# First full raw-Bass kernel for the AdaLN-conditioned low-rank layer followed by the fp8-quantised FFN, with hand-placed semaphores and re-used SBUF and PSUM

A Trainium2 kernel in raw Bass, reviewed for correctness before it was run.

## The reference

~~~python
import numpy as np
import jax
import jax.numpy as jnp
def _softmax(x, axis=-1):
    return jax.nn.softmax(x, axis=axis)
def _gelu(x):
    return jax.nn.gelu(x, approximate=True)
def _silu(x):
    return jax.nn.silu(x)
def _sigmoid(x):
    return jax.nn.sigmoid(x)
def _layernorm(x, axis=-1, eps=1e-05):
    m = jnp.mean(x, axis=axis, keepdims=True)
    v = jnp.var(x, axis=axis, keepdims=True)
    return (x - m) / jnp.sqrt(v + eps)
def _scatter_add(tgt, idx, src, axis=0):
    return tgt.at[idx].add(src)
def _segment_sum(src, seg, n):
    return jax.ops.segment_sum(src, seg, n)
kernel_name = 'mk_adaln_ffn_d1_seqx_r2_b68b1d'
def setup_inputs(seed: int=0):
    np.random.seed(seed)
    _w = jnp.asarray
    def _rec_inputs():
        import jax
        import jax.numpy as jnp
        _rk = jax.random.key(seed)
        x = -0.0002928 + 1 * jax.random.normal(jax.random.fold_in(_rk, 1), (8, 1024, 512), jnp.float32)
        _lenS = 1024 - jax.random.randint(jax.random.fold_in(_rk, 7), (8,), 0, max(1, 1024 // 4) + 1, jnp.int32)
        _lenS2 = 1024 - jax.random.randint(jax.random.fold_in(_rk, 8), (8,), 0, max(1, 1024 // 4) + 1, jnp.int32)
        cond_1024 = -0.00356592 + 0.997978 * jax.random.normal(jax.random.fold_in(_rk, 11), (8, 512), jnp.float32)
        return (x, cond_1024)
    x, cond_1024 = _rec_inputs()
    def _L0_cond_setup():
        import jax, jax.numpy as jnp
        import numpy as np
        B, T, D = (128, 32, 512)
        ADA, INTER, RANK = (512, 512, 8)
        LN_EPS = 1e-05
        def _layernorm(x, g, b):
            mu = jnp.mean(x, axis=-1, keepdims=True)
            var = jnp.var(x, axis=-1, keepdims=True)
            return (x - mu) * jax.lax.rsqrt(var + LN_EPS) * g + b
        key = jax.random.key(seed)
        ks = jax.random.split(key, 9)
        return {'x': jax.random.normal(ks[0], (B, T, D), dtype=jnp.float32), 'ada_emb': jax.random.normal(ks[1], (B, ADA), dtype=jnp.float32), 'base_layer': jax.random.normal(ks[2], (D, D), dtype=jnp.float32), 'w1': jax.random.normal(ks[3], (ADA, INTER), dtype=jnp.float32) * 0.02, 'b1': jnp.zeros((INTER,), dtype=jnp.float32), 'w2': jax.random.normal(ks[4], (INTER, 2 * D * RANK), dtype=jnp.float32) * 0.02, 'b2': jnp.zeros((2 * D * RANK,), dtype=jnp.float32), 'ln_g': jnp.ones((ADA,), dtype=jnp.float32), 'ln_b': jnp.zeros((ADA,), dtype=jnp.float32)}
    _L0_cond_all = _L0_cond_setup()
    _L0_cond_in = {k: v for k, v in _L0_cond_all.items() if k in ('base_layer', 'w1', 'b1', 'w2', 'b2', 'ln_g', 'ln_b')}
    del _L0_cond_all
    def _L0_ffn_setup():
        import jax, jax.numpy as jnp
        import numpy as np
        FP8_MAX = 448.0
        def quant_fp8(x):
            amax = jnp.max(jnp.abs(x)).astype(jnp.float32)
            scale = jnp.minimum(FP8_MAX / jnp.maximum(amax, 1e-12), FP8_MAX)
            x_fp8 = jnp.clip(x * scale, -FP8_MAX, FP8_MAX).astype(jnp.float8_e4m3fn)
            return (x_fp8, 1.0 / scale)
        key = jax.random.key(seed)
        k1, k2, k3 = jax.random.split(key, 3)
        B, S, IN, OUT = (4, 4096, 512, 512)
        input = jax.random.normal(k1, (B, S, IN), dtype=jnp.float32)
        bound = 1.0 / np.sqrt(IN)
        weight = jax.random.uniform(k2, (OUT, IN), dtype=jnp.float32, minval=-bound, maxval=bound)
        bias = jax.random.uniform(k3, (OUT,), dtype=jnp.float32, minval=-bound, maxval=bound)
        return {'input': input, 'weight': weight, 'bias': bias}
    _L0_ffn_all = _L0_ffn_setup()
    _L0_ffn_in = {k: v for k, v in _L0_ffn_all.items() if k in ('weight', 'bias')}
    del _L0_ffn_all
    return {'x': x, 'cond_1024': cond_1024, 'L0_cond_base_layer': _L0_cond_in['base_layer'], 'L0_cond_w1': _L0_cond_in['w1'], 'L0_cond_b1': _L0_cond_in['b1'], 'L0_cond_w2': _L0_cond_in['w2'], 'L0_cond_b2': _L0_cond_in['b2'], 'L0_cond_ln_g': _L0_cond_in['ln_g'], 'L0_cond_ln_b': _L0_cond_in['ln_b'], 'L0_ffn_weight': _L0_ffn_in['weight'], 'L0_ffn_bias': _L0_ffn_in['bias']}
def reference(x, cond_1024, L0_cond_base_layer, L0_cond_w1, L0_cond_b1, L0_cond_w2, L0_cond_b2, L0_cond_ln_g, L0_cond_ln_b, L0_ffn_weight, L0_ffn_bias):
    import jax
    import jax.numpy as jnp
    def _L0_cond_ref(x, ada_emb, base_layer, w1, b1, w2, b2, ln_g, ln_b):
        import jax, jax.numpy as jnp
        import numpy as np
        B, T, D = (128, 32, 512)
        ADA, INTER, RANK = (512, 512, 8)
        LN_EPS = 1e-05
        def _layernorm(x, g, b):
            mu = jnp.mean(x, axis=-1, keepdims=True)
            var = jnp.var(x, axis=-1, keepdims=True)
            return (x - mu) * jax.lax.rsqrt(var + LN_EPS) * g + b
        b, t, d = x.shape
        ae = _layernorm(ada_emb, ln_g, ln_b)
        h = jax.nn.gelu(ae @ w1 + b1, approximate=False)
        xw = h @ w2 + b2
        x_a, x_b = jnp.split(xw, 2, axis=-1)
        x_a = x_a.reshape(b, d, RANK)
        x_b = x_b.reshape(b, d, RANK)
        layer = base_layer[None, :, :] + jnp.einsum('bdr,bkr->bdk', x_a, x_b)
        out = jnp.einsum('btc,bco->bto', x, layer)
        return x + out
    def _L0_ffn_ref(input, weight, bias):
        import jax, jax.numpy as jnp
        import numpy as np
        FP8_MAX = 448.0
        def quant_fp8(x):
            amax = jnp.max(jnp.abs(x)).astype(jnp.float32)
            scale = jnp.minimum(FP8_MAX / jnp.maximum(amax, 1e-12), FP8_MAX)
            x_fp8 = jnp.clip(x * scale, -FP8_MAX, FP8_MAX).astype(jnp.float8_e4m3fn)
            return (x_fp8, 1.0 / scale)
        prev_shape = input.shape
        x2d = input.reshape(-1, weight.shape[1])
        w_fp8, w_scale = quant_fp8(weight)
        x_fp8, x_scale = quant_fp8(x2d)
        acc = jnp.matmul(x_fp8.astype(jnp.float32), w_fp8.astype(jnp.float32).T)
        out2d = (acc * (x_scale * w_scale) + bias).astype(jnp.bfloat16)
        out = out2d.reshape(*prev_shape[:-1], weight.shape[0]).astype(input.dtype)
        return out
    x = x + _L0_ffn_ref(_L0_cond_ref(x, cond_1024, L0_cond_base_layer, L0_cond_w1, L0_cond_b1, L0_cond_w2, L0_cond_b2, L0_cond_ln_g, L0_cond_ln_b), L0_ffn_weight, L0_ffn_bias)
    return x
_drawn_inputs = setup_inputs
def setup_inputs(seed=0):
    import zlib
    import numpy as np
    out = dict(_drawn_inputs(seed))
    spreads = {'L0_cond_b1': (0.0, 0.1),
     'L0_cond_b2': (0.0, 0.1),
     'L0_cond_ln_g': (1.0, 0.2),
     'L0_cond_ln_b': (0.0, 0.385)}
    factors = {'L0_ffn_bias': 29.165}
    for name, (base, spread) in spreads.items():
        noise = np.random.default_rng([zlib.crc32(name.encode()), seed]).standard_normal(out[name].shape)
        drawn = base * np.exp(spread * noise) if base else spread * noise
        out[name] = jnp.asarray(drawn.astype(out[name].dtype))
    for name, factor in factors.items():
        out[name] = (out[name] * factor).astype(out[name].dtype)
    return out
~~~

## The kernel

A first version; none has passed the check yet.

The kernel holds all eight batches in one SBUF tensor `y`, stages `w2` slices there first, and builds each batch's 512x512 layer from rank-8 factors. It keeps near-fp32 precision on fp32r matmuls by splitting every operand into high and low parts. It then takes a global maximum of y and rounds y and the weight to fp8 steps by integer arithmetic on bf16 bit patterns. Last come the exact bf16 FFN product and the add of the reloaded x. SP, ACT, DVE and PE run as a software pipeline over batches, ordered by counting semaphores, and ACT, DVE and PE loop with `Fori`.

~~~python
import concourse.bass as bass
from concourse import mybir
from contextlib import ExitStack
B, T, D = 8, 1024, 512
RANK = 8
P = 128
KC = D // P
N = 512
HALVES = T // N
CHUNK = KC * N
SIDES = 2
SLICES = SIDES * RANK
BR = B * RANK
LN_EPS = 1e-5
FP8_MAX = 448.0
HALF_STEP = 8.0
KEEP_MASK = -16
TO_SMALLEST_STEP = 1.5 * 2.0 ** (23 - 9)
def adaln_ffn(nc, x, cond, base, w1, b1, w2, b2, ln_g, ln_b, w, bias, out):
    f32, f32r, bf16, i16 = mybir.dt.float32, mybir.dt.float32r, mybir.dt.bfloat16, mybir.dt.int16
    ALU, ACT, AX = mybir.AluOpType, mybir.ActivationFunctionType, mybir.AxisListType
    LAST = B - 1
    ctx = ExitStack()
    with ctx:
        def sb(name, shape, dt, scope=ctx):
            return scope.enter_context(nc.sbuf_tensor(name, shape, dt))
        def sem(name):
            return ctx.enter_context(nc.semaphore(name))
        y = sb("y", [P, B, KC, T], f32)
        w_q = sb("w_q", [P, KC, D], bf16)
        ident = sb("ident", [P, P], f32)
        ones_row = sb("ones_row", [1, P], f32)
        rank_mask2 = sb("rank_mask2", [P, 2, B], f32)
        rank_mask = sb("rank_mask", [P, B], f32)
        b1_col = sb("b1_col", [P, KC], f32)
        g_col = sb("g_col", [P, KC], f32)
        lb_col = sb("lb_col", [P, KC], f32)
        bias_col = sb("bias_col", [P, KC], f32)
        tile_max = sb("tile_max", [P, 2 * B * HALVES], f32)
        part_max = sb("part_max", [P, 1], f32)
        w_part_max = sb("w_part_max", [P, 1], f32)
        w_max = sb("w_max", [P, 1], f32)
        all_max = sb("all_max", [1, 1], f32)
        sc = sb("sc", [P, 10], f32)
        w_scale, w_unscale, y_scale, unscale = (sc[:, n:n + 1] for n in (2, 3, 6, 8))
        ln_stats = sb("ln_stats", [B, nc.vector.BN_STATS_DIM], f32)
        ln_mv = sb("ln_mv", [B, nc.vector.BN_AGGR_DIM], f32)
        ln_s = sb("ln_s", [B, 3], f32)
        ae_t = sb("ae_t", [P, KC, B], f32)
        h_t = sb("h_t", [P, KC, B], f32)
        h_hi = sb("h_hi", [P, KC, B], f32r)
        w1_sb = y[:, LAST, 0:2, :].rearrange("p a (k n) -> p (a k) n", n=D)
        cond_sb = y[0:B, LAST, 2, 0:D]
        ae = y[0:B, LAST, 2, D:2 * D]
        early = ExitStack()
        with early:
            h_spread = sb("h_spread", [P, KC, RANK, P], f32r, early)
            b2_sb = sb("b2_sb", [BR, SIDES, D], f32, early)
            low_half = sb("low_half", [BR, D], f32, early)
            factor = sb("factor", [BR, D], f32, early)
        mid = ExitStack()
        with mid:
            layer_hi = sb("layer_hi", [P, KC, D], f32r, mid)
            layer_lo = sb("layer_lo", [P, KC, D], f32r, mid)
            layer_sum = [sb(f"layer_sum{g}", [P, KC, D // 2], f32, mid) for g in range(2)]
            base_sb = sb("base_sb", [P, KC, D], f32, mid)
            a_parts = sb("a_parts", [P, D], f32r, mid)
            b_hi = sb("b_hi", [P, D], f32r, mid)
            b_lo = sb("b_lo", [P, D], f32r, mid)
            a_own = sb("a_own", [P, D], f32r, mid)
            part_hi = [sb(f"part_hi{n}", [P, KC, N], f32r, mid) for n in range(2)]
            part_lo = [sb(f"part_lo{n}", [P, KC, N], f32r, mid) for n in range(2)]
        late = ExitStack()
        with late:
            resid1 = sb("resid1", [P, KC, T], f32, late)
            resid0 = sb("resid0", [P, KC, T], f32, late)
            sb("gap", [P, 4 * D], f32, late)
            y_q = [sb(f"y_q{n}", [P, KC, T], bf16, late) for n in range(2)]
            pattern = sb("pattern", [P, 2, 2 * T], i16, late)
            ffn = [sb(f"ffn{j}", [P, T], bf16, late) for j in range(KC)]
        ps = ctx.enter_context(nc.psum_tensor("ps", [P, 8, N], f32))
        ps_t, ps_h, ps_x = ps[:, 0, :], ps[:, 1, :], 4
        ps_bcast, ps_row = ps[:, 6, 0:1], ps[0:1, 7, 0:P]
        small_in = sem("small_in")
        w1_in = sem("w1_in")
        b2_in = sem("b2_in")
        base_in = sem("base_in")
        w_in = sem("w_in")
        w2_in = [sem(f"w2_in{n}") for n in range(4)]
        x_in = [sem(f"x_in{n}") for n in range(2)]
        resid_in = [sem(f"resid_in{n}") for n in range(2)]
        consts = sem("consts")
        own = sem("own")
        ln_var = sem("ln_var")
        ln_std = sem("ln_std")
        ae_ready = sem("ae_ready")
        ae_moved = sem("ae_moved")
        ae_t_ready = sem("ae_t_ready")
        h_sum = sem("h_sum")
        h_ready = sem("h_ready")
        spread_ready = sem("spread_ready")
        w2_hi = sem("w2_hi")
        w2_lo = sem("w2_lo")
        w2_used = sem("w2_used")
        low_ready = sem("low_ready")
        factor_read = sem("factor_read")
        b_ready = sem("b_ready")
        b_copied = sem("b_copied")
        base_ready = sem("base_ready")
        own_ready = sem("own_ready")
        layer_mm = sem("layer_mm")
        layer_summed = sem("layer_summed")
        layer_hi_ready = sem("layer_hi_ready")
        layer_lo_ready = sem("layer_lo_ready")
        x_hi = sem("x_hi")
        x_lo = sem("x_lo")
        y_mm = sem("y_mm")
        y_kept = sem("y_kept")
        y_maxed = sem("y_maxed")
        wait_carrier = sem("wait_carrier")
        w_part_ready = sem("w_part_ready")
        w_max_ready = sem("w_max_ready")
        w_steps = sem("w_steps")
        w_q_ready = sem("w_q_ready")
        max_steps = sem("max_steps")
        part_max_ready = sem("part_max_ready")
        max_row = sem("max_row")
        all_max_ready = sem("all_max_ready")
        max_bcast = sem("max_bcast")
        scale_ready = sem("scale_ready")
        unscale_ready = sem("unscale_ready")
        y_scaled = sem("y_scaled")
        q_rounded = sem("q_rounded")
        q_cut = sem("q_cut")
        q_ready = sem("q_ready")
        ffn_mm = sem("ffn_mm")
        ffn_ready = sem("ffn_ready")
        added = sem("added")
        stored = sem("stored")
        def high_half(ap):
            return ap.bitcast(i16).rearrange("p k (n two) -> p k n two", two=2)[:, :, :, 1]
        def w2_slice(n):
            return y[:, n // 2, 2 * (n % 2):2 * (n % 2) + 2, :].rearrange("p a (k n) -> p (a k) n", n=N)
        w_stage = y[:, LAST, 0:2, :]
        w_pattern = y[:, LAST, 2:3, :].rearrange("p a n -> p (a n)").bitcast(i16).rearrange("p (k n) -> p k n", k=2)
        def resid(b, first):
            return (resid0, resid1)[b] if first else y[:, b - 2, :, :]
        block = ctx.enter_context(nc.Block())
        @block.sync
        def _(sp):
            for dst, src in ((cond_sb, cond), (g_col[:, :], ln_g), (lb_col[:, :], ln_b),
                             (b1_col[:, :], b1), (bias_col[:, :], bias)):
                sp.dma_start(dst, src).then_inc(small_in, 16)
            sp.dma_start(w1_sb, w1).then_inc(w1_in, 16)
            for n in range(4):
                sp.dma_start(w2_slice(n), w2[n]).then_inc(w2_in[n], 16)
            for b in range(B):
                sp.dma_start(b2_sb[RANK * b:RANK * (b + 1), :, :], b2).then_inc(b2_in, 16)
            for n in range(4, SLICES):
                sp.wait_ge(w2_in[n % 4], 16 * (n // 4))
                if n == SLICES - 2:
                    sp.wait_ge(h_sum, KC)
                sp.dma_start(w2_slice(n), w2[n]).then_inc(w2_in[n % 4], 16)
            sp.dma_start(base_sb[:, :, :], base).then_inc(base_in, 16)
            def load_x(b, par, before):
                sp.wait_ge(w2_hi, 2 * b + 2)
                sp.wait_ge(w2_lo, 2 * b + 2)
                if before is not None:
                    sp.wait_ge(x_in[par], before)
                sp.dma_start(y[:, b, :, :], x[b]).then_inc(x_in[par], 16)
            load_x(0, 0, None)
            load_x(1, 1, None)
            sp.wait_ge(w2_hi, SLICES)
            sp.wait_ge(w2_lo, SLICES)
            sp.dma_start(w_stage, w).then_inc(w_in, 16)
            for b in range(2, B):
                if b == LAST:
                    sp.wait_ge(w_q_ready, 1)
                load_x(b, b % 2, 16 * (b // 2))
            sp.wait_ge(layer_hi_ready, 2 * B)
            sp.wait_ge(layer_lo_ready, 2 * B)
            sp.dma_start(resid0[:, :, :], x[0]).then_inc(resid_in[0], 16)
            sp.wait_ge(y_mm, 4 * B)
            sp.dma_start(resid1[:, :, :], x[1]).then_inc(resid_in[1], 16)
            def batch(b, par, first, more):
                if more:
                    sp.wait_ge(q_rounded, 2 * b + 2)
                    sp.wait_ge(resid_in[par], 16 * (b // 2 + 1))
                    sp.dma_start(y[:, b, :, :], x[b + 2]).then_inc(resid_in[par], 16)
                for h in range(2):
                    sp.wait_ge(added, 4 * b + 2 * h + 2)
                    sp.dma_start(out[b, :, 2 * h:2 * h + 2, :], resid(b, first)[:, 2 * h:2 * h + 2, :]).then_inc(stored, 16)
            batch(0, 0, True, True)
            batch(1, 1, True, True)
            for b in range(2, B):
                batch(b, b % 2, False, b + 2 < B)
            sp.wait_ge(stored, 16 * 2 * B)
        @block.gpsimd
        def _(pool):
            pool.memset(ident[:, :], 0.0).then_inc(consts, 1)
            pool.memset(rank_mask2[:, :, :], 1.0).then_inc(consts, 1)
            pool.memset(ones_row[:, :], 1.0).then_inc(consts, 1)
            pool.wait_ge(consts, 3)
            pool.affine_select(out=ident[:, :], in_=ident[:, :], compare_op=ALU.not_equal, fill=1.0, base=0,
                               pattern=[[-1, P]], channel_multiplier=1).then_inc(consts, 1)
            pool.affine_select(out=rank_mask2[:, :, :], in_=rank_mask2[:, :, :], compare_op=ALU.is_ge, fill=0.0,
                               base=0, pattern=[[-BR, 2], [-RANK, B]], channel_multiplier=1).then_inc(consts, 1)
            pool.wait_ge(consts, 5)
            pool.affine_select(out=rank_mask2[:, :, :], in_=rank_mask2[:, :, :], compare_op=ALU.is_ge, fill=0.0,
                               base=RANK - 1, pattern=[[BR, 2], [RANK, B]], channel_multiplier=-1).then_inc(consts, 1)
            pool.wait_ge(w_part_ready, 1)
            pool.partition_all_reduce(w_max[:, :], w_part_max[:, :], P, bass.bass_isa.ReduceOp.max)\
                .then_inc(w_max_ready, 1)
        @block.scalar
        def _(act):
            act.wait_ge(ln_var, 1)
            act.activation(ln_s[:, 1:2], ln_s[:, 0:1], ACT.Sqrt).then_inc(ln_std, 1)
            for m in range(KC):
                act.wait_ge(h_sum, KC)
                act.activation(h_t[:, m, :], ps_h[:, B * m:B * (m + 1)], ACT.Gelu,
                               bias=b1_col[:, m:m + 1]).then_inc(h_ready, 1)
            def split_w2(i, n):
                act.wait_ge(w2_in[n], 16 * i + 16)
                if isinstance(i, int) and i == 0 and n < 2:
                    pass
                else:
                    act.wait_ge(w2_used, 4 * i + n - 1)
                act.activation(part_hi[n % 2][:, :, :],
                               y[:, 2 * i + n // 2, 2 * (n % 2):2 * (n % 2) + 2, :].rearrange("p a (k n) -> p (a k) n", n=N),
                               ACT.Copy).then_inc(w2_hi, 1)
            def move_low(s):
                act.wait_ge(w2_used, RANK * (s + 1))
                if s == 1:
                    act.wait_ge(factor_read, 1)
                act.activation(low_half[:, :], ps[BR:P, ps_x + s, :], ACT.Copy).then_inc(low_ready, 1)
            def split_x(b, h, par):
                if isinstance(b, int) and b == 0:
                    act.wait_ge(w2_used, SLICES - 1 + h)
                else:
                    act.wait_ge(y_mm, 4 * b + 2 * h - 2)
                act.wait_ge(x_in[par], 16 * ((b + 2 - par) // 2) if isinstance(b, int) else 8 * (b - par) + 16)
                act.activation(part_hi[h][:, :, :], y[:, b, :, N * h:N * (h + 1)], ACT.Copy).then_inc(x_hi, 1)
            def keep_y(b, h, g, first_bank, waited=False):
                if not waited:
                    act.wait_ge(y_mm, 4 * b + 2 * h + g + 1)
                    if not isinstance(b, int):
                        act.sem_inc(wait_carrier, 1)
                bank = first_bank + 2 * g
                act.activation(y[:, b, 2 * g:2 * g + 2, N * h:N * (h + 1)], ps[:, bank:bank + 2, :],
                               ACT.Copy).then_inc(y_kept, 1)
            def split_layer(b, g):
                act.wait_ge(layer_summed, 2 * b + g + 1)
                if not (isinstance(b, int) and b == 0):
                    act.wait_ge(y_mm, 4 * b - 1 + g)
                act.activation(layer_hi[:, :, D // 2 * g:D // 2 * (g + 1)], layer_sum[g][:, :, :],
                               ACT.Copy).then_inc(layer_hi_ready, 1)
            def batch(b, par, last=False):
                split_x(b, 1, par)
                keep_y(b, 0, 0, 4 * par)
                if not last:
                    split_x(b + 1, 0, 1 - par)
                keep_y(b, 0, 1, 4 * par, waited=not last)
                for g in range(2):
                    if not last:
                        split_layer(b + 1, g)
                    keep_y(b, 1, g, 4 * (1 - par if last else par), waited=not last)
            for n in range(4):
                split_w2(0, n)
            with act.Fori(1, 3) as i:
                for n in range(4):
                    split_w2(i, n)
            move_low(0)
            for n in range(4):
                split_w2(3, n)
            split_x(0, 0, 0)
            move_low(1)
            act.wait_ge(b_ready, 1)
            act.activation(b_hi[BR:P, :], b_hi[0:BR, :].bitcast(f32), ACT.Copy).then_inc(b_copied, 1)
            act.wait_ge(b_ready, 2)
            act.activation(b_lo[BR:P, :], b_lo[0:BR, :].bitcast(f32), ACT.Copy).then_inc(b_copied, 1)
            for g in range(2):
                split_layer(0, g)
            batch(0, 0)
            with act.Fori(0, (B - 2) // 2) as i:
                batch(2 * i + 1, 1)
                batch(2 * i + 2, 0)
            batch(LAST, LAST % 2, last=True)
            def scale_y(b, h):
                act.activation(y[:, b, 2 * h:2 * h + 2, :], y[:, b, 2 * h:2 * h + 2, :], ACT.Copy,
                               scale=y_scale).then_inc(y_scaled, 1)
            def finish_ffn(b, j):
                act.wait_ge(ffn_mm, 4 * b + j + 1)
                if not (isinstance(b, int) and b == 0):
                    act.wait_ge(added, 4 * b + j - 3)
                act.activation(ffn[j][:, :], ps[:, 2 * j:2 * j + 2, :].rearrange("p a n -> p (a n)"), ACT.Identity,
                               bias=bias_col[:, j:j + 1], scale=unscale).then_inc(ffn_ready, 1)
            act.wait_ge(scale_ready, 1)
            act.wait_ge(y_kept, 4 * B)
            for h in range(2):
                scale_y(0, h)
            act.wait_ge(unscale_ready, 1)
            def second(b, last=False):
                for h in range(2):
                    if not last:
                        scale_y(b + 1, h)
                    finish_ffn(b, 2 * h)
                    finish_ffn(b, 2 * h + 1)
            second(0)
            with act.Fori(0, (B - 2) // 2) as i:
                second(2 * i + 1)
                second(2 * i + 2)
            second(LAST, last=True)
        @block.vector
        def _(dve):
            count = [0]
            def then(instruction):
                count[0] += 1
                instruction.then_inc(own, 1)
                dve.wait_ge(own, count[0])
            dve.wait_ge(small_in, 16 * 5)
            then(dve.bn_stats(out=ln_stats[:, :], in_=cond_sb))
            then(dve.bn_aggr(out=ln_mv[:, :], in_=ln_stats[:, :]))
            dve.tensor_scalar(ln_s[:, 0:1], ln_mv[:, 1:2], LN_EPS, None, ALU.add).then_inc(ln_var, 1)
            dve.wait_ge(ln_std, 1)
            then(dve.reciprocal(ln_s[:, 2:3], ln_s[:, 1:2]))
            dve.tensor_scalar(ae, cond_sb, ln_mv[:, 0:1], ln_s[:, 2:3], ALU.subtract, ALU.mult)\
                .then_inc(ae_ready, 1)
            for k in range(KC):
                dve.wait_ge(ae_moved, KC)
                dve.tensor_scalar(ae_t[:, k, :], ps_t[:, B * k:B * (k + 1)], g_col[:, k:k + 1], lb_col[:, k:k + 1],
                                  ALU.mult, ALU.add).then_inc(ae_t_ready, 1)
            then(dve.memset(h_spread[:, :, :, :].bitcast(f32), 0.0))
            dve.wait_ge(h_ready, KC)
            then(dve.tensor_copy(h_hi[:, :, :], h_t[:, :, :]))
            for r in range(RANK):
                dve.tensor_copy(h_spread[:, :, r, r:BR:RANK], h_hi[:, :, :].bitcast(f32))
                last = dve.tensor_tensor(h_spread[:, :, r, BR + r:P:RANK], h_t[:, :, :], h_hi[:, :, :].bitcast(f32),
                                         ALU.subtract)
            last.then_inc(spread_ready, 1)
            dve.wait_ge(consts, 6)
            dve.tensor_tensor(rank_mask[:, :], rank_mask2[:, 0, :], rank_mask2[:, 1, :], ALU.add).then_inc(own, 1)
            count[0] += 1
            def split_w2(i, n):
                dve.wait_ge(w2_hi, 4 * i + n + 1)
                dve.tensor_tensor(part_lo[n % 2][:, :, :],
                                  y[:, 2 * i + n // 2, 2 * (n % 2):2 * (n % 2) + 2, :].rearrange("p a (k n) -> p (a k) n", n=N),
                                  part_hi[n % 2][:, :, :].bitcast(f32), ALU.subtract).then_inc(w2_lo, 1)
            def sum_factor(s):
                dve.wait_ge(low_ready, s + 1)
                dve.tensor_tensor(factor[:, :], ps[0:BR, ps_x + s, :], low_half[:, :], ALU.add).then_inc(factor_read, 1)
                dve.wait_ge(factor_read, s + 1)
                if s == 0:
                    dve.wait_ge(b2_in, 16 * B)
                then(dve.tensor_tensor(factor[:, :], factor[:, :], b2_sb[:, s, :], ALU.add))
            def own_rows(b):
                dve.tensor_scalar(a_own[:, :], a_parts[:, :].bitcast(f32), rank_mask[:, b:b + 1] if isinstance(b, int)
                                  else rank_mask[:, bass.ds(b, 1)], None, ALU.mult).then_inc(own_ready, 1)
            def split_x(b, h):
                dve.wait_ge(x_hi, 2 * b + h + 1)
                dve.tensor_tensor(part_lo[h][:, :, :], y[:, b, :, N * h:N * (h + 1)],
                                  part_hi[h][:, :, :].bitcast(f32), ALU.subtract).then_inc(x_lo, 1)
            def sum_layer(b, first_bank):
                for g in range(2):
                    dve.wait_ge(layer_mm, 2 * b + g + 1)
                    if not (isinstance(b, int) and b == 0):
                        dve.wait_ge(layer_hi_ready, 2 * b + g - 1)
                    bank = first_bank + 2 * g
                    dve.tensor_tensor(layer_sum[g][:, :, :], ps[:, bank:bank + 2, :].rearrange("p a (c n) -> p (a c) n", c=2),
                                      base_sb[:, :, D // 2 * g:D // 2 * (g + 1)],
                                      ALU.add).then_inc(layer_summed, 1)
            def split_layer(b, g):
                dve.wait_ge(layer_hi_ready, 2 * b + g + 1)
                dve.tensor_tensor(layer_lo[:, :, D // 2 * g:D // 2 * (g + 1)], layer_sum[g][:, :, :],
                                  layer_hi[:, :, D // 2 * g:D // 2 * (g + 1)].bitcast(f32), ALU.subtract)\
                    .then_inc(layer_lo_ready, 1)
            def max_y(b, h, g):
                dve.wait_ge(y_kept, 4 * b + 2 * h + g + 1)
                at = 4 * b + 2 * h + g
                dve.tensor_reduce(tile_max[:, at:at + 1] if isinstance(b, int) else tile_max[:, bass.ds(at, 1)],
                                  y[:, b, 2 * g:2 * g + 2, N * h:N * (h + 1)], AX.XY, ALU.max,
                                  apply_absolute_value=True).then_inc(y_maxed, 1)
            def batch(b, par, last=False):
                if not last:
                    own_rows(b + 1)
                split_x(b, 1)
                for g in range(2):
                    max_y(b, 0, g)
                if not last:
                    sum_layer(b + 1, 4 * (1 - par))
                    split_x(b + 1, 0)
                for g in range(2):
                    if not last:
                        split_layer(b + 1, g)
                    max_y(b, 1, g)
            for n in range(4):
                split_w2(0, n)
            with dve.Fori(1, 3) as i:
                for n in range(4):
                    split_w2(i, n)
            sum_factor(0)
            then(dve.tensor_copy(a_parts[0:BR, :], factor[:, :]))
            then(dve.tensor_tensor(a_parts[BR:P, :], factor[:, :], a_parts[0:BR, :].bitcast(f32), ALU.subtract))
            own_rows(0)
            for n in range(4):
                split_w2(3, n)
            dve.wait_ge(base_in, 16)
            for k in range(KC):
                last = dve.tensor_tensor(base_sb[:, k, P * k:P * (k + 1)], base_sb[:, k, P * k:P * (k + 1)],
                                         ident[:, :], ALU.add)
            last.then_inc(base_ready, 1)
            split_x(0, 0)
            sum_factor(1)
            dve.tensor_copy(b_hi[0:BR, :], factor[:, :]).then_inc(b_ready, 1)
            dve.wait_ge(b_ready, 1)
            dve.tensor_tensor(b_lo[0:BR, :], factor[:, :], b_hi[0:BR, :].bitcast(f32), ALU.subtract)\
                .then_inc(b_ready, 1)
            dve.wait_ge(base_ready, 1)
            sum_layer(0, 4)
            for g in range(2):
                split_layer(0, g)
            batch(0, 0)
            step = [0]
            def w_then(instruction):
                step[0] += 1
                instruction.then_inc(w_steps, 1)
                dve.wait_ge(w_steps, step[0])
            dve.wait_ge(w_in, 16)
            dve.tensor_reduce(w_part_max[:, :], w_stage, AX.XY, ALU.max, apply_absolute_value=True)\
                .then_inc(w_part_ready, 1)
            dve.wait_ge(w_max_ready, 1)
            w_then(dve.tensor_scalar(sc[:, 0:1], w_max[:, :], 1e-12, None, ALU.max))
            w_then(dve.reciprocal(sc[:, 1:2], sc[:, 0:1]))
            w_then(dve.tensor_scalar(w_scale, sc[:, 1:2], FP8_MAX, FP8_MAX, ALU.mult, ALU.min))
            w_then(dve.reciprocal(w_unscale, w_scale))
            w_then(dve.tensor_scalar(w_stage, w_stage, w_scale, None, ALU.mult))
            w_then(dve.tensor_scalar(w_pattern, high_half(w_stage), HALF_STEP, None, ALU.add))
            w_then(dve.tensor_scalar(w_pattern, w_pattern, KEEP_MASK, None, ALU.bitwise_and))
            dve.tensor_scalar(w_q[:, :, :].rearrange("p (a k) n -> p a (k n)", a=2), w_pattern.bitcast(bf16),
                              TO_SMALLEST_STEP, TO_SMALLEST_STEP, ALU.add, ALU.subtract).then_inc(w_q_ready, 1)
            with dve.Fori(0, (B - 2) // 2) as i:
                batch(2 * i + 1, 1)
                batch(2 * i + 2, 0)
            batch(LAST, LAST % 2, last=True)
            dve.wait_ge(y_maxed, 4 * B)
            dve.tensor_reduce(part_max[:, :], tile_max[:, :], AX.X, ALU.max).then_inc(part_max_ready, 1)
            dve.wait_ge(max_row, 1)
            dve.tensor_reduce(all_max[:, :], ps_row, AX.X, ALU.max).then_inc(all_max_ready, 1)
            dve.wait_ge(max_bcast, 1)
            dve.tensor_scalar(sc[:, 4:5], ps_bcast, 1e-12, None, ALU.max).then_inc(max_steps, 1)
            dve.wait_ge(max_steps, 1)
            dve.reciprocal(sc[:, 5:6], sc[:, 4:5]).then_inc(max_steps, 1)
            dve.wait_ge(max_steps, 2)
            dve.tensor_scalar(y_scale, sc[:, 5:6], FP8_MAX, FP8_MAX, ALU.mult, ALU.min).then_inc(scale_ready, 1)
            dve.wait_ge(scale_ready, 1)
            dve.reciprocal(sc[:, 7:8], y_scale).then_inc(max_steps, 1)
            dve.wait_ge(max_steps, 3)
            dve.tensor_scalar(unscale, sc[:, 7:8], w_unscale, None, ALU.mult).then_inc(unscale_ready, 1)
            def round_up(b, h):
                dve.wait_ge(y_scaled, 2 * b + h + 1)
                dve.tensor_scalar(pattern[:, h, :].rearrange("p (k n) -> p k n", k=2), high_half(y[:, b, 2 * h:2 * h + 2, :]), HALF_STEP, None,
                                  ALU.add).then_inc(q_rounded, 1)
            def cut(b, h):
                dve.wait_ge(q_rounded, 2 * b + h + 1)
                dve.tensor_scalar(pattern[:, h, :], pattern[:, h, :], KEEP_MASK, None, ALU.bitwise_and)\
                    .then_inc(q_cut, 1)
            def small_steps(b, h, par):
                dve.wait_ge(q_cut, 2 * b + h + 1)
                if h == 0 and not (isinstance(b, int) and b < 2):
                    dve.wait_ge(ffn_mm, 4 * b - 4)
                dve.tensor_scalar(y_q[par][:, 2 * h:2 * h + 2, :].rearrange("p k n -> p (k n)"),
                                  pattern[:, h, :].bitcast(bf16), TO_SMALLEST_STEP, TO_SMALLEST_STEP,
                                  ALU.add, ALU.subtract).then_inc(q_ready, 1)
            def add_x(b, j, par, first):
                if j == 0:
                    dve.wait_ge(resid_in[par], 16 * (b // 2 + 1) if isinstance(b, int) else 8 * (b - par) + 16)
                dve.wait_ge(ffn_ready, 4 * b + j + 1)
                at = resid(b, first)[:, j, :]
                dve.tensor_tensor(at, at, ffn[j][:, :], ALU.add).then_inc(added, 1)
            def second(b, par, first=False, last=False):
                for h in range(2):
                    if not last:
                        round_up(b + 1, h)
                        cut(b + 1, h)
                        small_steps(b + 1, h, 1 - par)
                    add_x(b, 2 * h, par, first)
                    add_x(b, 2 * h + 1, par, first)
            for h in range(2):
                round_up(0, h)
                cut(0, h)
                small_steps(0, h, 0)
            second(0, 0, first=True)
            second(1, 1, first=True)
            with dve.Fori(0, (B - 4) // 2) as i:
                second(2 * i + 2, 0)
                second(2 * i + 3, 1)
            second(LAST - 1, (LAST - 1) % 2)
            second(LAST, LAST % 2, last=True)
        @block.tensor
        def _(pe):
            pe.wait_ge(consts, 6)
            pe.wait_ge(ae_ready, 1)
            for k in range(KC):
                pe.matmul(ps_t[:, B * k:B * (k + 1)], y[0:B, LAST, 2, D + P * k:D + P * (k + 1)], ident[0:B, 0:B],
                          start=True, stop=True).then_inc(ae_moved, 1)
            pe.wait_ge(w1_in, 16)
            pe.wait_ge(ae_t_ready, KC)
            for m in range(KC):
                for k in range(KC):
                    last = pe.matmul(ps_h[:, B * m:B * (m + 1)], y[:, LAST, k // 2, D * (k % 2) + P * m:D * (k % 2) + P * (m + 1)], ae_t[:, k, :],
                                     start=(k == 0), stop=(k == KC - 1))
                last.then_inc(h_sum, 1)
            pe.wait_ge(spread_ready, 1)
            with pe.Fori(0, SIDES) as s:
                for r in range(RANK):
                    pe.wait_ge(w2_lo, RANK * s + r + 1)
                    for k in range(KC):
                        for part in (part_hi, part_lo):
                            last = pe.matmul(ps[:, ps_x + s, :], h_spread[:, k, r, :], part[r % 2][:, k, :],
                                             start=(r == 0 and k == 0 and part is part_hi),
                                             stop=(r == RANK - 1 and k == KC - 1 and part is part_lo))
                    last.then_inc(w2_used, 1)
            def layer(b, first_bank):
                pe.wait_ge(own_ready, b + 1)
                for g in range(2):
                    if not (isinstance(b, int) and b < 2):
                        pe.wait_ge(y_kept, 4 * b - 5 + g)
                    cols = slice(D // 2 * g, D // 2 * (g + 1))
                    for c in range(KC):
                        at = ps[:, first_bank + 2 * g + c // 2, D // 2 * (c % 2):D // 2 * (c % 2 + 1)]
                        pe.matmul(at, a_own[:, P * c:P * (c + 1)], b_hi[:, cols], start=True, stop=False)
                        last = pe.matmul(at, a_own[:, P * c:P * (c + 1)], b_lo[:, cols], start=False, stop=True)
                    last.then_inc(layer_mm, 1)
            def x_layer(b, h, first_bank, last_tile=False):
                pe.wait_ge(x_lo, 2 * b + h + 1)
                for g in range(2):
                    if h == 0:
                        pe.wait_ge(layer_lo_ready, 2 * b + g + 1)
                    else:
                        pe.wait_ge(y_kept, 4 * b - 2 + g + 1 if last_tile else 4 * b + g + 1)
                    for m in range(2):
                        c = 2 * g + m
                        for k in range(KC):
                            w_hi = layer_hi[:, k, P * c:P * (c + 1)]
                            w_lo = layer_lo[:, k, P * c:P * (c + 1)]
                            for w_part, x_part in ((w_hi, part_hi), (w_hi, part_lo), (w_lo, part_hi)):
                                last = pe.matmul(ps[:, first_bank + c, :], w_part, x_part[h][:, k, :],
                                                 start=(k == 0 and w_part is w_hi and x_part is part_hi),
                                                 stop=(k == KC - 1 and w_part is w_lo))
                    last.then_inc(y_mm, 1)
            def batch(b, par, last=False):
                x_layer(b, 0, 4 * par)
                if not last:
                    layer(b + 1, 4 * (1 - par))
                x_layer(b, 1, 4 * (1 - par if last else par), last_tile=last)
            pe.wait_ge(b_copied, 2)
            layer(0, 4)
            batch(0, 0)
            with pe.Fori(0, (B - 2) // 2) as i:
                batch(2 * i + 1, 1)
                batch(2 * i + 2, 0)
            batch(LAST, LAST % 2, last=True)
            pe.wait_ge(part_max_ready, 1)
            pe.wait_ge(y_kept, 4 * B)
            pe.matmul(ps_row, part_max[:, :], ident[:, :], start=True, stop=True).then_inc(max_row, 1)
            pe.wait_ge(all_max_ready, 1)
            pe.matmul(ps_bcast, ones_row[:, :], all_max[:, :], start=True, stop=True).then_inc(max_bcast, 1)
            def ffn_product(b, par, j, ks):
                for k in ks:
                    for h in range(HALVES):
                        last = pe.matmul(ps[:, 2 * j + h, :], w_q[:, k, P * j:P * (j + 1)],
                                         y_q[par][:, k, N * h:N * (h + 1)], start=(k == 0), stop=(k == KC - 1))
                return last
            pe.wait_ge(w_q_ready, 1)
            pe.wait_ge(scale_ready, 1)
            for h in range(2):
                pe.wait_ge(q_ready, h + 1)
                for j in range(KC):
                    last = ffn_product(0, 0, j, range(2 * h, 2 * h + 2))
                    if h == 1:
                        last.then_inc(ffn_mm, 1)
            def second(b, par):
                pe.wait_ge(q_ready, 2 * b + 2)
                for j in range(KC):
                    pe.wait_ge(ffn_ready, 4 * b + j - 3)
                    ffn_product(b, par, j, range(KC)).then_inc(ffn_mm, 1)
            with pe.Fori(0, (B - 2) // 2) as i:
                second(2 * i + 1, 1)
                second(2 * i + 2, 0)
            second(LAST, LAST % 2)
def kernel(x, cond_1024, L0_cond_base_layer, L0_cond_w1, L0_cond_b1, L0_cond_w2, L0_cond_b2, L0_cond_ln_g,
           L0_cond_ln_b, L0_ffn_weight, L0_ffn_bias):
    import numpy as np
    import concourse.bacc as bacc
    from concourse.bass_utils import run_bass_kernel_spmd
    def rows(a):
        a = np.asarray(a)
        return a.reshape(KC, P, -1).transpose(1, 0, 2)
    def column(a):
        return np.asarray(a).reshape(KC, P).T
    w2 = np.asarray(L0_cond_w2)
    b2 = np.asarray(L0_cond_b2)
    arrays = {
        "x": np.asarray(x).reshape(B, T, KC, P).transpose(0, 3, 2, 1),
        "cond": np.asarray(cond_1024),
        "base": rows(L0_cond_base_layer),
        "w1": rows(L0_cond_w1),
        "b1": column(L0_cond_b1),
        "w2": w2.reshape(KC, P, SIDES, D, RANK).transpose(2, 4, 1, 0, 3).reshape(SLICES, P, KC, D),
        "b2": b2.reshape(SIDES, D, RANK).transpose(2, 0, 1),
        "ln_g": column(L0_cond_ln_g),
        "ln_b": column(L0_cond_ln_b),
        "w": rows(np.asarray(L0_ffn_weight).T),
        "bias": column(L0_ffn_bias),
    }
    arrays = {f"in_{k}": np.ascontiguousarray(v) for k, v in arrays.items()}
    nc = bacc.Bacc("TRN2", target_bir_lowering=False, num_devices=1)
    args = [nc.dram_tensor(k, v.shape, mybir.dt.from_np(v.dtype), kind="ExternalInput").ap()
            for k, v in arrays.items()]
    out = nc.dram_tensor("out", (B, P, KC, T), mybir.dt.float32, kind="ExternalOutput").ap()
    adaln_ffn(nc, *args, out)
    got = run_bass_kernel_spmd(nc, [arrays], core_ids=[0]).results[0]["out"]
    return np.ascontiguousarray(got.transpose(0, 3, 2, 1).reshape(B, T, D))
~~~

## The check

The check is the build for the chip, then a run in the instruction-level simulator with its race detector on. The run must end, and the outputs must be finite and agree with the reference within bounds. The ways it can end:

A. it passes
B. a data race: two accesses to the same memory (SBUF, PSUM or DRAM) that nothing orders, a PSUM bank conflict among them
C. a semaphore race: a wait that different increments can meet, or an increment or clear that is not ordered with a wait and can change what the wait sees
D. deadlock or hang: instructions wait on each other for ever, whether the build finds the cycle, the simulator stops, or the run times out
E. NaN or inf turns up in an output or on the way
F. wrong values: finite, but they differ from the reference by more than the check allows
G. a read of memory that was never written or still holds another tile's data, or an access out of bounds
H. the build refuses the kernel: no space, an operand or instruction that the hardware rules do not allow, or a check of the builder such as low-precision accumulation
I. the chip stops the program with an error

## The review, before the run

**SBUF space and overlays.** `y` takes 128 KiB, `w_q` 4 KiB, the small tensors about 2 KiB and `mid` 72 KiB. That is 206 KiB of roughly 208 usable, which is tight but fits.
- `early` ends at 24 KiB, so it overlays only `layer_hi`, `layer_lo` and `layer_sum`. Those are first written behind `layer_mm`, and PE reaches `layer(0, 4)` only after `b_copied` is 2. By then `h_spread`, `b2_sb`, `low_half` and `factor` are dead.
- `resid0` covers `layer_sum` and `base_sb`; it waits for `layer_hi_ready` and `layer_lo_ready` at 16.
- `resid1` covers `layer_hi` and `layer_lo`; it waits for `y_mm` at 32.
- `y_q`, `pattern` and `ffn` cover the part buffers. They are written only behind `max_bcast`, after all x matmuls.

**w2 pipeline.** Slice s=4i+n waits `w2_used >= s-1`, so slice s-2 has left the double buffer. DVE follows through `w2_hi` and PE through `w2_lo`. Slices 14 and 15 overwrite w1, cond and `ae`, and SP waits `h_sum` at 4 first. `load_x(b)` waits both counters at 2b+2. Safe.

**Part and layer buffers.** `split_x` waits `y_mm >= 4b+2h-2`, the end of `x_layer(b-1,h)`. `split_layer` waits `4b-1+g`, the end of that column half. The `waited=True` copies need 4b+2 and 4b+3+g, exactly what the preceding split waited for. `own_rows(b+1)` follows DVE's own wait on `layer_mm` 2b+2, so `a_own` is free.

**PSUM banks.** `layer(b)` re-uses the banks of `x_layer(b-2,1)` and waits `y_kept >= 4b-5+g`, which is that copy's count. Half 1 waits `4b+g+1`. The last tile moves to banks 0–3 and waits `4b-2+g+1`, the copy of batch 6. `start=True` on a neighbouring column group clears only written bits of a finished group (the Trainium skill, PSUM page), so the data stands. The first FFN product opens eight groups in eight separate banks.

**Second phase.** `y_q[par]` is re-used after `ffn_mm >= 4b-4`, all of batch b-2. `ffn[j]` is re-used after `added >= 4b+j-3`, and its banks after `ffn_ready >= 4b+j-3`. x[b+2] enters `y[:, b]` after `q_rounded >= 2b+2`, the last read. `resid_in` climbs 16 to 64 per parity, and the loop form `8*(b-par)+16` gives 32 for b=2 and b=3. Loop ranges agree: batches 1–6 inside, 7 outside; DVE's second phase loops 2–5 with 0, 1, 6 and 7 written out.

**Semaphores and deadlock.** Each `w2_in`, `x_in` and `resid_in` has one DMA in flight. `small_in`, `b2_in` and `stored` are waited only at their totals. Compute counters have one incrementing engine each. SP's wait on `w_q_ready` blocks x[7] and what SP issues behind it, none of which is needed earlier. No cycle found. Same-engine DVE read-after-write is covered by waits such as those on `own`, `w_steps`, `factor_read`, `b_ready`, `base_ready`, `y_maxed`, `max_steps`, `scale_ready`, `q_rounded` and `q_cut`.

**Numerics.** Adding 8 and masking with -16 keeps three mantissa bits, half up; exact ties are rare. 1.5·2^14 has an fp32 step of 2^-9, the e4m3 subnormal step. A scaled maximum slightly over 448 rounds back to 448, because the next boundary is 464. The weight scale clamps to 448 as in the reference. `base_sb` plus identity supplies the x residual inside the layer.

**Layouts.** `h_spread` places high parts in rows 8b+r and low parts in 64+8b+r. `rank_mask` selects both bands. The w1, x and layer chunk indices agree with the host transposes.

**Doubtful.**
- `sp.dma_start(w_stage, w)` pairs [128,2,1024] with [128,4,512]. The bytes agree per partition, but this is the one DMA whose shapes differ. It deserves the least trust, as a builder may insist on equal shapes.
- `high_half(y[:, b, ...])` bitcasts fp32 to int16 at a register-held index, so the offset must be rescaled.
- `h_spread` is zeroed through an fp32 view and then feeds fp32r matmuls.

All three are builder questions; no ordering fault was found.

A 0.61, B 0.06, C 0.02, D 0.04, E 0.02, F 0.08, G 0.02, H 0.14, I 0.01

Forecast: A

## The result

The version passed the check.

## Why

The run shows that the version passes. It does not show which waits were necessary. The reasons below come from counting in the code, and every slip named is not run.

**PSUM banks 0–7 between PE, ACT and DVE.** `layer(b + 1, 4 * (1 - par))` writes the banks that `x_layer(b-1, 1)` filled. Its wait, `pe.wait_ge(y_kept, 4 * b - 5 + g)` taken at b+1, is 4b-1+g. The copy `keep_y(b-1, 1, g)` is number 4(b-1)+2+g+1, which is the same value. With `- 6` in its place this wait alone would no longer cover that copy. The wait on `own_ready` at b+2 would still cover it, because DVE issues `own_rows(b + 1)` after `max_y(b-1, 1, 1)`, which waits for `y_kept` at 4b. The last tile moves to banks 0–3 and waits for `4 * b - 2 + g + 1`. At b=7 this is 27+g, and `keep_y(6, 1, g)` is copy 24+2+g+1, also 27+g.

**Copies without a wait of their own.** `keep_y(b, 0, 1, 4 * par, waited=not last)` relies on `split_x(b + 1, 0, 1 - par)` just above it. That split waits for `y_mm` at 4(b+1)-2 = 4b+2, the count of the tile to be copied. In the same way `split_layer(b + 1, g)` waits for 4(b+1)-1+g = 4b+3+g, which `keep_y(b, 1, g)` needs. Moving either split below its copy would remove the only wait on the matmul. In the last batch there is no split, and `waited=not last` restores the explicit wait.

**`y` as staging.** Slices 2b and 2b+1 of w2 lie where x[b] will land, and `load_x` waits for both `w2_hi` and `w2_lo` at 2b+2. Slices 14 and 15 cover w1, cond and `ae`; `sp.wait_ge(h_sum, KC)` holds them until PE has finished. x[7] covers `w_stage` and `w_pattern`, and `sp.wait_ge(w_q_ready, 1)` holds it. That wait closes no cycle, because DVE produces `w_q` between `batch(0, 0)` and its loop, long before batch 7 is needed.

**Overlaid tensors.** `early` is 16+4+2+2 = 24 KiB and lies under `layer_hi`, `layer_lo` and `layer_sum` only. `resid0` covers `layer_sum` and `base_sb`, last read for batch 7, hence the waits at 2·8 = 16. `resid1` covers `layer_hi` and `layer_lo`, hence `y_mm` at 32. `sb("gap", ...)` is 8 KiB, the size of `a_parts` to `a_own`. It puts `y_q` under `part_hi`, and `pattern` with `ffn` under `part_lo`.

**Second phase.** `small_steps` waits for `ffn_mm` at 4b-4, the four products of each batch through b-2, before re-using `y_q[par]`. PE's `ffn_ready` and ACT's `added` both wait for 4b+j-3, which is item j of batch b-1.

**Numerics.** bf16 keeps 7 mantissa bits. Adding 8 and masking with -16 drops 4, leaving the 3 of e4m3. Cutting off the low 16 bits first cannot change a half-up decision. `TO_SMALLEST_STEP` is 1.5·2^14, where fp32 steps by 2^-9. For the same scaled value, only exact ties and small values rounded twice can differ from the reference's rounding. The scaled values may themselves differ slightly, because the kernel multiplies by a reciprocal and sums split matmuls.

**What the pass settles and leaves open.** The three builder questions are answered: the `w_stage` load of unequal shapes, `high_half` at a loop index, and the fp32-view memset of `h_spread` were all accepted. The run does not show the margin to the error bound, nor which waits could be loosened.

## On a chip

A simulator pass leaves open how the chip's Gelu and Sqrt tables move values across fp8 rounding boundaries. The Trainium skill, on the page "ScalarE: Activation LUTs", says these are piecewise cubics built to error budgets, with a loose one for sqrt. How close the simulator comes to them, and to the chip's fp32r matmul, is not shown.

## The review in hindsight

The forecast was right. The step that decided it was counting each re-use wait against the number of the access it must follow, for instance that the unwaited copies need "4b+2 and 4b+3+g, exactly what the preceding split waited for". The overlays of `early`, `mid` and `late` were treated in a similar way: each was listed with the tensors beneath it and the wait that guards it.

The named least-trusted place, the `w_stage` load, was harmless. The review had already found that the bytes agree per partition: 2·1024 equals 4·512. What remained was a builder rule that nothing printed above settles, so weight on H was reasonable.

One weakness is that "No cycle found" is backed by a single example, the wait on `w_q_ready`. A trip of `batch` walked across ACT, DVE and PE would have supported it better. ACT's `split_x(b + 1, 0)` waits for x and for `y_mm` at 4b+2, and neither depends on DVE's `sum_layer(b + 1)`.

## What to carry to other kernels

Where one wait serves two instructions, compute the count each needs and confirm that the shared wait reaches both; then check the last trip, where the first of the two may be missing. Where tensors overlay each other, lay them out in bytes, name each engine's last access to each region and match it to the wait before the first new write. As the Trainium skill's "PSUM — Partial Sum Buffer" page warns, order PSUM by bank and not by address, so list the banks of every tile next to the copy that frees them.
